# A change to a kernel

A Trainium2 kernel in raw Bass. Each change is traced through the code before it is run; then its result is given, and at the end why.

## The inputs

The reference program's inputs, by name, type and shape:

~~~text
x: float32 [32, 128, 128]
ctx_768: float32 [32, 128, 96]
mask_BxS_bk0: bool [32, 128]
L0_xattn_Wq: float32 [128, 128]
L0_xattn_Wkv: float32 [256, 96]
L0_ffn_router_w: float32 [128, 8]
L0_ffn_router_b: float32 [8]
L0_ffn_w1: float32 [8, 128, 256]
L0_ffn_b1: float32 [8, 256]
L0_ffn_w2: float32 [8, 256, 128]
L0_ffn_b2: float32 [8, 128]
L1_xattn_w_q: float32 [128, 1024]
L1_xattn_w_k: float32 [96, 1024]
L1_xattn_w_v: float32 [96, 1024]
L1_xattn_w_out: float32 [1024, 128]
L1_xattn_b_out: float32 [128]
L1_ffn_w_router: float32 [16, 128]
L1_ffn_gate_up_proj: float32 [16, 128, 512]
L1_ffn_down_proj: float32 [16, 256, 128]
L1_ffn_w_gate: float32 [256, 128]
L1_ffn_w_up: float32 [256, 128]
L1_ffn_w_down: float32 [128, 256]
~~~

## The kernel

This version passes the check below. Parts that the changes do not touch are left out, as marked.

~~~python
import numpy as np
import concourse.bass as bass
from concourse import mybir
from contextlib import ExitStack
F32 = mybir.dt.float32
BF16 = mybir.dt.bfloat16
I32 = mybir.dt.int32
U8 = mybir.dt.uint8
ALU = mybir.AluOpType
ACT = mybir.ActivationFunctionType
AX = mybir.AxisListType
NB = 32
P = 128
DM = 128
DC = 96
NH = 16
QH = 4
# ... lines 18 to 20 left out
CB = DC // 32
UC = NH * D1 // QH
# ... lines 23 to 26 left out
NQD = NB // QH
# ... lines 28 to 118 left out
    return [(name, n) for name, n in order if inside(n)]
def bank_for(name, n, b):
    if b >= LAST:
        return ({"oT0": 2, "oT1": 0, "y": 2} if n == LAST else {"oT0": 0, "oT1": 2, "y": 0})[name]
    if n == 0 and name in ("q0", "q1"):
        return {"q0": 2, "q1": 1}[name]
    return {"q0": 0, "q1": 2, "oT0": 1, "oT1": 2, "y": 2}[name]
def moved_at(b):
    ns = {-2: (0, 1), -1: (), 0: (2, 3)}.get(b, (b + 3,))
    return [n for n in ns if inside(n)]
FILL1, BANK_USES = {}, [0, 0, 0]
for _b in STEPS1:
    for _f in step_fills(_b):
        _k = bank_for(*_f, _b)
        FILL1[_f] = (_k, BANK_USES[_k])
        BANK_USES[_k] += 1
def ranked_at(b):
    if b == LAST:
        return NQD - 2
    q = (b - 2 * QH) // QH
    return q if b % QH == 0 and 0 <= q < NQD - 2 else None
MOVED1 = {b: max(b + 1, 0) for b in STEPS1}
MOVED1[-1] = 0
XMOVE = {n: b for b in STEPS1 for n in moved_at(b)}
STATS_UPFRONT = 3 * QH
ROOTS_AT = {2: 3, 4: 4, 6: 5, 8: 6, 10: 7}
def first_stats(b):
    return b + 1 + sum(b > t for t in (1, 3))
def stats_at(b):
    return [n for n in (2 * b + 12, 2 * b + 13) if 0 <= b and n < NB]
LOAD_WARM, FIRST_WARM, SCATTER_WARM = 8, 3, 20
NWARM, STEP_WARM, TILE_WARM, GAP_WARM = 12, 4, 2, (3, 2, 3, 2)
ENDING, ENDING_WARM = (NB - 2, NB - 1), (3, 3)
NCK = CAP // P
CAPS = CAP + P
NCELL = NCK * E0
NT0 = 2 * NB + E0 - 1
TABLE0 = 4 * (-(-NT0 // 4))
def stored_by_pool(n):
    return n % 2 == 1
def stores_of_tiles(r, n):
    return len(range(r, n, Y0))
SOON_TILES = {0: 2 * E0, 2: 4 * E0, 4: NT0}
# ... lines 162 to 168 stand in the diff
SPILLS = NSPILL // 2
def reloaded(n):
    return SPILLS + (n - 2) // 2 + 1
def ctx_load(n):
    return 16 * ((n - NKV) // 2 + 1)
NT1, TILES1 = NB + E1, NB + E1 - 1
ROUND_UP = 1.5 * 2 ** 23 * P
PAIRED = 4 * LAST - 1
def output_bank(k):
    return 1 if k >= PAIRED and k % 2 else 0
ZROW = E0 * CAPS
RING = 8
SENT = DM + 2
W1 = SENT + DM
SCORE, ID = DM, DM + 1
CAP1 = NB * P + P
ZROW1 = E1 * CAP1
SURPLUS = TILES1 - NB
XRING, YSEMS, XSEMS = NB, 8, 6
DEEP = 4
BEHIND = 3
FIRST_SHARED = 16
LATE = 2 * CB * UC + 2 * CB * P + NH * D1 + NCH * DM
XPARTS = 4
XB = NB // XPARTS
EPARTS = 4
ZR = 4
NFILLS = 3
X0, Y0 = 6, 6
LAG0 = X0 + 4
DRAIN0 = 4
def shared_slot(b):
    return b % 4 if b >= 4 else b % 2
def shared_before(b):
    return b - 4 if b >= 8 else 2 if b >= 6 else b - 2
PADS_READY, LAST_READY, TILES_READY = [NROUNDS + NQD + k for k in range(3)]
FIRST_SENT = 2 * QH + 2
def sent_at(b):
    if b < FIRST_SENT:
        return ()
    if b < LAST - 1:
        return (b - FIRST_SENT,)
    return tuple(range(LAST - 1 - FIRST_SENT + 2 * (b - LAST + 1), LAST + 1 - FIRST_SENT + 2 * (b - LAST + 1)))
# ... lines 212 to 232 left out
def build(nc, a, out):
    ctx = ExitStack()
    with ctx:
        def sb(name, shape, dt=F32):
            return ctx.enter_context(nc.sbuf_tensor(name, shape, dt))
        def sem(name):
            return ctx.enter_context(nc.semaphore(name))
        rows = sb("rows", [P, NB, W1])
        x = rows[:, :, SENT:W1]
        qpadf = rows[:, :, 0:DM].rearrange("p (u j) n -> p u j n", j=QH)
        ident = sb("ident", [P, P])
        identb = sb("identb", [P, P], BF16)
        cmx1 = [sb(f"cmxb{p}", [P, P], BF16) for p in range(2)]
        cT1 = [sb(f"cTb{p}", [P, P], BF16) for p in range(2)]
        sel4 = sb("sel4", [P, QH, P], BF16)
        hm4 = sb("hm4", [P, QH])
        mask8 = sb("mask8", [P, NB], U8)
        mask = sb("mask", [P, NB])
        mhalf = sb("mhalf", [P, NB])
        st1, st2 = [sb(f"st{n}q", [P, 2, 6]) for n in (1, 2)]
        mv1, mv2 = [sb(f"mv{n}q", [P, NB, 2]) for n in (1, 2)]
        ve1, ve2, rp1, rs1, rs2, nb1, nb2 = [sb(n, [P, NB]) for n in ("vea", "veb", "rpa", "rsa", "rsb", "nba", "nbb")]
        table = sb("table", [P, 1])
        einv = sb("einv", [P, QH])
        stA, stF = [[sb(f"st{n}{p}", [P, 6]) for p in range(2)] for n in "AF"]
        mvA, mvF = [sb(f"mv{n}", [P, NB, 2]) for n in "AF"]
        veA, rsA, veF, rstd = [sb(n, [P, NB]) for n in ("veA", "rsA", "veF", "rstd")]
        xrn = [sb(f"xrn{p}", [DM, P]) for p in range(2)]
        wq0 = sb("wq0", [DM, DM])
        wk0 = sb("wk0", [DC, DM])
        wv0 = sb("wv0", [DC, DM])
        late = sb("late", [P, LATE])
        at = [n * CB * UC for n in range(3)]
        wk1, wv1 = [late[:, at[n]:at[n + 1]].rearrange("p (u c) -> p u c", u=CB) for n in range(2)]
        wq1 = late[:, at[2] + 2 * CB * P:LATE - NCH * DM]
        wo1 = late[:, LATE - NCH * DM:LATE].rearrange("p (c d) -> p c d", c=NCH)
        bo1 = sb("bo1", [P, DM])
        xn = [sb(f"xn{p}", [P, DM]) for p in range(2)]
        ctxT = [late[:, at[2] + p * CB * P:at[2] + (p + 1) * CB * P].rearrange("p (u c) -> p u c", u=CB) for p in range(2)]
        va1 = [[sb(f"va1{p}{n}", [P, NH, D1 + 1], BF16) for n in "hl"] for p in range(2)]
        rden = sb("rden", [P, 2, QH])
        with ExitStack() as front_only:
            def fsb(name, shape, dt=F32):
                return front_only.enter_context(nc.sbuf_tensor(name, shape, dt))
            vq = [fsb(f"vq{p}", [P, QH, NH, 32]) for p in range(2)]
# ... lines 278 to 283 stand in the diff
            qpadfb = fsb("qpadfb", [P, 2 * QH, QH, P], BF16)
            oE = [fsb(f"oE{p}", [P, QH * P]) for p in range(2)]
            xqT = fsb("xqT", [DM, QH * P])
            cmx = [fsb(f"cmx{p}", [P, P], BF16) for p in range(2)]
            cT4 = [fsb(f"cT4{p}", [P, P], BF16) for p in range(2)]
            xrTq = fsb("xrTq", [DM, QH * P])
            rdenf = fsb("rdenf", [P, QH, QH])
            o0 = fsb("o0", [P, DM])
        kT, qT = [[sb(f"{n}{p}", [P, NCH, P]) for p in range(2)] for n in ("kTs", "qTs")]
        kTb, qTb = [[sb(f"{n}{p}", [P, NCH, P], BF16) for p in range(2)] for n in ("kTb", "qTb")]
        pT = [sb(f"pT{h}", [P, 2, QH, P]) for h in range(2)]
        ph = [sb(f"ph{h}", [P, 2, QH, P], BF16) for h in range(2)]
        pl = [sb(f"pl{h}", [P, 2, QH, P], BF16) for h in range(2)]
        o1s = sb("o1s", [P, 2 * NH, D1])
        o1 = [o1s[:, p * NH:(p + 1) * NH, :] for p in range(2)]
        oT = sb("oT", [P, NCH, P])
        hT = [sb(f"hT{p}", [P, 2, 2 * P]) for p in range(2)]
        sg = [sb(f"sg{p}", [P, 2, P]) for p in range(2)]
        xsT = [sb(f"xsT{p}", [DM, 2, P]) for p in range(2)]
        gb = [sb(f"gb{r}", [P, DM]) for r in range(RING)]
        sel1 = sb("sel1", [P, NCH, P], BF16)
        wgu = sb("wgu", [DM, 2 * F1])
        wdn = sb("wdn", [P, 2, DM])
        tri = sb("tri", [P, P], BF16)
        ones = sb("ones", [P, P], BF16)
        rw = [sb("rw0", [DM, E0]), sb("rw1", [DM, E1])]
        rb0 = sb("rb0", [P, E0])
        rev = sb("rev", [P, E1])
        base0 = sb("base0", [P, E0])
        region1 = sb("region1", [P, E1])
        past1, padrow = sb("past1", [P, E1]), sb("padrow", [1, E1], I32)
        trowf, trow = sb("trowf", [P, 1]), sb("trow", [1, NT1], I32)
        cellc = sb("cellc", [P, NCELL + 1 + NCK])
        rowno = sb("rowno", [P, 1])
        tiota = sb("tiota", [1, TABLE0])
        unit = sb("unit", [P, NCELL])
        RT = [P, NB, E1]
        lg, wk, oh1, oh2, rk = [sb(n, RT) for n in ("lg", "wk", "oh1", "oh2", "rk")]
        selq1, rkq1 = sb("selq1", [P, QH, E1], BF16), sb("rkq1", [P, QH, E1])
        sumq1, selsum1 = sb("sumq1", [P, E1], BF16), sb("selsum1", [P, E1], BF16)
        ids = sb("ids", [P, NB], I32)
        triw = wk[:, 0:P // E1, :].rearrange("p b e -> p (b e)")
        sel4w = sb("sel4w", [P, QH])
        v1, v2, v3, v4 = [sb(n, [P, NB]) for n in ("v1", "v2", "v3", "v4")]
# ... lines 328 to 351 left out
        wk96, wv96 = [rows[0:DC, n * NCH:(n + 1) * NCH, 0:DM] for n in range(2)]
# ... lines 353 to 378 left out
        sf = ctx.enter_context(nc.psum_tensor("sf", [P, 4, 512], F32))
# ... lines 380 to 382 left out
        bank = [sf[:, n, :] for n in range(4)] + [mf[:, n, :] for n in range(2)] + [of[:, :]]
        cf0, cf = sf[:, 0, 0:P // 2].bitcast(BF16), mf[:, 0, 0:P // 2].bitcast(BF16)
        S1, M1p, J1 = sf[:, 0:2, :], mf, [sf[:, 2, :], sf[:, 3, :], jf[:, :]]
# ... lines 386 to 393 left out
        later_loaded, experts_loaded, weights_loaded = sem("later_loaded"), sem("experts_loaded"), sem("weights_loaded")
# ... lines 395 to 398 left out
        ctxq_in = [sem(f"ctxq_in{p}") for p in range(2)]
# ... lines 400 to 421 left out
            def __init__(self, n):
                self.scattered = sem(f"scattered_{n}")
                self.xs_in = [sem(f"xs_in{n}{p}") for p in range((X0, XSEMS)[n])]
                self.staged = sem(f"staged_{n}")
                self.xt_full = sem(f"xt_full_{n}")
                self.xt_evac = sem(f"xt_evac_{n}")
                self.y_out = [sem(f"y_out{n}{p}") for p in range((Y0, YSEMS)[n])]
                if n == 0:
                    self.h_full, self.h_done = sem("h_full"), sem("h_done")
                    self.y_full, self.y_evac = sem("y_full"), sem("y_evac")
                    self.w_in = sem("w_in")
                    return
                self.scaled = sem("scaled")
                self.w_in = sem("shared_w_in")
                self.g_full = sem("g_full")
                self.sg_done = sem("sg_done")
                self.sh_done = sem("sh_done")
                self.sy_full = sem("sy_full")
                self.sy_done = sem("sy_done")
        M0, M1 = Moe(0), Moe(1)
        class Layer:
            def __init__(self):
                self.ctx_in = [sem(f"ctx_in{p}") for p in range(2)]
                self.pj_full = [sem(f"pj_full{n}") for n in range(3)]
                self.pj_free = [sem(f"pj_free{n}") for n in range(3)]
                self.kf_io, self.v_io = [[sem(f"{n}_io{p}") for p in range(2)] for n in ("kf", "v")]
                self.kb_done = sem("kb_done")
                self.k_full, self.k_free, self.v_full, self.v_free = [sem(n) for n in ("k_full", "k_free", "v_full", "v_free")]
                (self.s_full, self.exp_done, self.m_full, self.max_done, self.c_full, self.c_done, self.moved_full,
                 self.moved_done, self.lg_done, self.pl_done, self.vh_done, self.pv_full,
                 self.pv_free, self.biased) = [sem(n) for n in (
                     "s_full", "exp_done", "m_full", "max_done", "c_full", "c_done", "moved_full", "moved_done",
                     "lg_done", "pl_done", "vh_done", "pv_full", "pv_free", "biased")]
                self.ph_done = [sem(f"ph_done{h}") for h in range(2)]
                self.veA_done, self.rsA_done, self.xn_ready = [sem(n) for n in ("veA_done", "rsA_done", "xn_ready")]
                self.veF_done, self.rsF_done, self.xnF_ready = [sem(n) for n in ("veF_done", "rsF_done", "xnF_ready")]
            def bank_of(self, name, n):
                return FILL1[name, n][0]
            def full(self, eng, name, n):
                eng.wait_ge(self.pj_full[FILL1[name, n][0]], FILL1[name, n][1] + 1)
            def free(self, eng, name, n):
                eng.wait_ge(self.pj_free[FILL1[name, n][0]], FILL1[name, n][1] + 1)
        L1 = Layer()
# ... lines 465 to 471 stand in the diff
                    sp.dma_start(x[:, bs, :], a["x"][:, bs, :]).then_inc(done, 16)
                def quad(n):
                    batches(slice(n * QH, (n + 1) * QH), x_in[n + 1] if n < QH - 1 else x_rest)
                def ctx_quad(n):
                    sp.dma_start(ctxq[n % 2][:, :], a["ctxT"][:, n * QH * P:(n + 1) * QH * P])\
                        .then_inc(ctxq_in[n % 2], 16)
                batches(slice(0, 2), x_in[0])
                batches(slice(2, QH), x_in[1])
                ctx_quad(0)
                quad(1)
                sp.wait_ge(mask_loaded, 16)
                sp.wait_ge(q_loaded, 48)
                quad(2)
                ctx_quad(1)
                for n in range(3, NQD):
                    quad(n)
                def load(pairs, done):
                    for dst, name in pairs:
                        sp.dma_start(dst[(slice(None),) * len(dst.shape)], a[name]).then_inc(done, 16)
                weights = ((wq1, "wq1"), (wk1, "wk1"), (wv1, "wv1"), (wo1, "wo1"))
                late = ((bo1, "bo1"), (rw[1], "rw1"), (rb0, "rb0"), (rev, "rev"), (base0, "base0"), (region1, "region1"), (rowno, "rowno"),
                        (tiota, "tiota"), (ids, "ids"), (rw[0], "rw0"), (triw, "tri"), (cellc, "cellc"))
                zeros = [[(buf, r, min(ZR * P, last - r) // P) for r in range(first, last, ZR * P)]
                         for buf, first, last in ((buf0, 0, ZROW), (buf1, ZROW1, ZROW1 + SURPLUS * P))]
                outputs = [(eo0, r, min(ZR * P, ZROW + P - r) // P) for r in range(0, ZROW + P, ZR * P)]
                assert len(zeros[0]) == NZERO[0] and len(zeros[1]) == NZERO[1] and len(late) == NLATER // 16
                assert len(outputs) == NCLEAR
                at_batches = (2, 3, 4, 5, 6, 7)
                def background(b):
                    if 2 <= b < EPARTS + 2:
                        es = slice((b - 2) * E1 // EPARTS, (b - 1) * E1 // EPARTS)
                        sp.dma_start(gu[:, es, :], a["gu"][:, es, :]).then_inc(experts_loaded, 16)
                    if b == EPARTS + 2:
                        load(((wgu, "wgu"), (wdn, "wdn")), M1.w_in)
                    if b in at_batches:
                        for buf, r, m in zeros[1][at_batches.index(b)::len(at_batches)]:
                            sp.dma_start(buf[r:r + m * P, :].rearrange("(p m) d -> p m d", p=P), zero[:, 0:m, :])\
                                .then_inc(zeroed[1], 16)
                def ctx_batch(b):
                    sp.dma_start(ctxT[b % 2][:, :, :], a["ctxP"][:, b, :, :]).then_inc(L1.ctx_in[b % 2], 16)
                def keep_keys(i):
                    p, flat = i % 2, "p c n -> p (c n)"
                    sp.wait_ge(L1.k_free, 2 * i + 2)
# ... lines 515 to 534 left out
                            .then_inc(L1.v_io[n % 2], 16)
                load(((zero, "zero"),), zero_loaded)
                load(late, later_loaded)
                def spread_quad(n):
                    p, us = n % 2, slice(QH * (n % 2), QH * (n % 2) + QH)
                    sp.wait_ge(j_free, J_USE["q", n] + 1)
                    if n == 1:
                        sp.wait_ge(qpad_clear, 2)
                    if n >= 2:
                        sp.wait_ge(mf_full, 2 * QH * (n - 1))
                        sp.wait_ge(sf_full, 4 * QH * (n - 1))
                    for to, src, done in ((qpadfb, qTqb, qpadfb_in), (qpadf, qTq, qpadf_in)):
                        for j in range(QH):
                            sp.dma_start(to[j::QH, us, j, :], src[p][j::QH, :].rearrange("p (u n) -> p u n", u=QH))\
                                .then_inc(done[p], 16)
                for n in range(1, NQD):
                    spread_quad(n)
                    if n + 1 < NQD:
                        sp.wait_ge(j_full, J_USE["v", n - 1] + 1)
                        if n == 1:
                            sp.wait_ge(o_full, O_USE["k", 0] + 1)
                        else:
                            sp.wait_ge(j_full, J_USE["k", n - 1] + 1)
                        ctx_quad(n + 1)
                    if n == 1:
                        sp.wait_ge(zero_loaded, 16)
                    if n <= NFILLS:
                        for buf, r, m in zeros[0][n - 1::NFILLS]:
                            sp.dma_start(buf[r:r + m * P, :].rearrange("(p m) d -> p m d", p=P), zero[:, 0:m, 0:DM])\
                                .then_inc(zeroed[0], 16)
                    else:
                        m = n - NFILLS - 1
                        for buf, r, k in outputs[m::NQD - NFILLS - 1]:
                            sp.dma_start(buf[r:r + k * P, :].rearrange("(p m) d -> p m d", p=P), zero[:, 0:k, 0:DM])\
                                .then_inc(cleared, 16)
                        load(weights[m:m + 1], weights_loaded)
                        load(((w1r, "w1"), (w2r, "w2"), (b2r, "b2"))[m:m + 1], M0.w_in)
                sp.wait_ge(j_full, J_USE["v", NQD - 2] + 1)
                sp.wait_ge(j_full, J_USE["k", NQD - 2] + 1)
                ctx_quad(0)
                sp.wait_ge(j_full, J_USE["v", NQD - 1] + 1)
                sp.wait_ge(j_full, J_USE["k", NQD - 1] + 1)
                ctx_quad(1)
# ... lines 578 to 583 stand in the diff
                                   for way in ("in", "out")]
                def row_of(way, registers, t, limit):
                    if t % 4 == 0:
                        sp.load(registers[t // 4 % 2], tiles0[0:1, way, t:t + 4])
                    return sp.snap(registers[t // 4 % 2][t % 4], min_val=0, max_val=limit)
                def fetch_tile(t):
                    if t == 0:
                        sp.wait_ge(tiles_ready, 3)
                        sp.wait_ge(sf_full, 4 * NB)
                        sp.wait_ge(M0.scattered, 16 * 2 * NB)
                    need(sp, M0.xt_full, t - X0 + 1)
                    row = row_of(1, row_in, t, ZROW - P)
                    sp.dma_start(xs[t % X0], buf0[bass.ds(row, P), :]).then_inc(M0.xs_in[t % X0], 16)
                def store_tile(n):
                    if stored_by_pool(n):
                        return
                    if n == 0:
                        sp.wait_ge(cleared, 16 * NCLEAR)
                    sp.wait_ge(M0.y_evac, n + 1)
                    row = row_of(2, row_out, n, ZROW + TABLE0 * P)
                    sp.dma_start(eo0[bass.ds(row, P), :], ysb[n % Y0]).then_inc(M0.y_out[n % Y0], 16)
                for t in range(NT0 + LAG0):
                    if t < NT0:
                        fetch_tile(t)
                    if t >= LAG0:
                        store_tile(t - LAG0)
                ctx_batch(NKV)
                ctx_batch(NKV + 1)
                reload_keys(2)
                for b in range(1, NB):
                    if 2 <= b + 1 < NKV:
                        reload_values(b + 1)
                    if 2 <= b + 2 < NKV:
                        reload_keys(b + 2)
                    if NKV + 2 <= b + 1 < NB:
                        sp.wait_ge(L1.v_full, b)
                        ctx_batch(b + 1)
                    background(b - LIGHT)
                def pad_experts():
                    sp.wait_ge(slots_ready, PADS_READY)
                    for e in range(PADS_SP):
                        if e % 4 == 0:
                            sp.load(row_out[e // 4 % 2], padrow[0:1, e:e + 4])
                        row = sp.snap(row_out[e // 4 % 2][e % 4], min_val=0, max_val=ZROW1 - P)
                        sp.dma_start(buf1[bass.ds(row, P), :].rearrange("(p m) d -> p m d", m=ZR), zero[0:P // ZR, :, :]).then_inc(zeroed[1], 16)
                def experts_down(k):
                    es = slice(k * E1 // EPARTS, (k + 1) * E1 // EPARTS)
# ... lines 631 to 633 left out
                    if k == EPARTS - 1:
                        L1.full(sp, "y", LAST)
                    sp.dma_start(down1[:, es, :, :], a["dn"][:, es, :, :]).then_inc(weights_loaded, 16)
# ... lines 637 to 653 left out
                for k in range(EPARTS):
# ... lines 655 to 671 left out
            def _(pool):
# ... lines 673 to 734 left out
                def front():
# ... lines 736 to 740 left out
                    for b in STEPS:
                        if b == QH:
                            pool.wait_ge(later_loaded, NLATER)
# ... lines 744 to 893 left out
            def _(pe):
# ... lines 895 to 899 left out
                def fill_front(what, n):
                    p = n % 2
                    if (what, n) == ("k", 0):
                        pe.wait_ge(k_loaded, 16)
                        pe.wait_ge(ctxq_in[0], 16)
                        nc.tensor.matmul(of[:, :], wk0[:, :], ctxq[0][:, :], start=True, stop=True).then_inc(o_full, 1)
# ... lines 906 to 921 left out
                    elif what == "k":
                        pe.wait_ge(ctxq_in[p], 16 * (n // 2 + 1))
                        last = nc.tensor.matmul(jf[:, :], wk0[:, :], ctxq[p][:, :], start=True, stop=True)
                    else:
                        pe.wait_ge(ctxq_in[p], 16 * (n // 2 + 1))
                        for u in range(QH):
                            last = nc.tensor.matmul(jf[:, u * P:(u + 1) * P], ctxq[p][:, u * P:(u + 1) * P], wv0[:, :],
                                                    start=True, stop=True)
                    last.then_inc(j_full, 1)
                def scores(b):
# ... lines 932 to 934 left out
                    else:
                        pe.wait_ge(qpadf_in[q % 2], NPADS * ((q + 1) // 2))
                    need(pe, expf_done, 2 * b)
                    pe.wait_ge(cf_done, b + 1)
                    for c in range(QH):
                        rows = slice(32 * c, 32 * c + 32)
                        nc.tensor.matmul(sf[:, c, :], kTq[q % 2][rows, u * P:(u + 1) * P], qpadf[rows, s, :, :],
# ... lines 942 to 944 left out
                    for j in range(QH):
                        for c in range(QH):
                            rows = slice(32 * c, 32 * c + QH)
                            last = nc.tensor.matmul(sf[:, c, j * P:(j + 1) * P], sel4[rows, j, :], cT4[p][rows, :],
# ... lines 949 to 951 left out
                def coarse(b, half):
                    q, u, s = b // QH, b % QH, b % (2 * QH)
                    if half == 0:
# ... lines 955 to 957 left out
                        else:
                            pe.wait_ge(j_free, J_USE["k", q] + 1)
                            pe.wait_ge(qpadfb_in[q % 2], NPADS * ((q + 1) // 2))
# ... lines 961 to 963 left out
                    for j in range(QH):
                        for c in range(2):
                            rows = slice(64 * half + 32 * c, 64 * half + 32 * c + 32)
# ... lines 967 to 971 left out
                    need(pe, expf_done, 2 * (b - 1) + 1)
                    nc.tensor.transpose(cf0, cmx[b % 2][:, :], identb[:, :]).then_inc(cf_full, 1)
                def values(b):
                    p, q, u = b % 2, b // QH, b % QH
                    pe.wait_ge(j_free, J_USE["v", q] + 1)
                    pe.wait_ge(expf_done, 2 * b + 2)
                    need(pe, o_free, O_USE["pv", b])
                    for j in range(QH):
                        for c in range(QH):
                            h = QH * c + j
                            last = nc.tensor.matmul(of[32 * c:32 * c + 32, j * P:(j + 1) * P], vq[q % 2][:, u, h, :],
                                                    pTf[p][:, h, :], start=True, stop=True)
                    last.then_inc(o_full, 1)
                def logits_front(n):
                    pe.wait_ge(o_free, O_USE["lg", n])
                    if rows_beside(n):
                        pe.wait_ge(j_free, J_USE["rT", n] + 1)
                    for u in range(QH):
                        last = nc.tensor.matmul(of[:, u * E0:(u + 1) * E0], xrTq[:, u * P:(u + 1) * P], rw[0][:, :],
                                                start=True, stop=True)
                    last.then_inc(o_full, 1)
                def warm_coarse(n):
                    pe.wait_ge(maxf_done, 2 * NB)
                    for _ in range(n):
                        nc.tensor.matmul(mf[:, 0, :], ones[:, :], ones[:, :].unsqueeze(1).broadcast_to([P, QH, P]),
                                         start=True, stop=True)
                def rank_front(r):
                    nb = len(round_batches(r))
                    flat = selq[:, 0:nb, :].rearrange("p b e -> p (b e)")
                    pe.wait_ge(sel_ready, r + 1)
                    need(pe, o_free, O_USE["rank", r])
                    nc.tensor.matmul(of[:, 0:nb * E0], tri[:, :], flat, start=True, stop=False)
                    for j in range(1, nb):
                        nc.tensor.matmul(of[:, j * E0:nb * E0], ones[:, :], flat[:, 0:(nb - j) * E0], start=False, stop=False)
                    last = nc.tensor.matmul(of[:, 0:nb * E0], ones[:, :], selsum[:, :].unsqueeze(1).broadcast_to([P, nb, E0]),
                                            start=False, stop=True)
                    if r == NROUNDS - 1:
                        nc.tensor.matmul(of[:, nb * E0:(nb + 1) * E0], ones[:, :], selsum[:, :], start=True, stop=False)
                        for j in range(nb):
                            last = nc.tensor.matmul(of[:, nb * E0:(nb + 1) * E0], ones[:, :], flat[:, j * E0:(j + 1) * E0],
                                                    start=False, stop=(j == nb - 1))
                    last.then_inc(o_full, 1)
                def cells_across():
# ... lines 1015 to 1031 stand in the diff
                    n = KVS[i]
                    if (i, half) == (0, 0):
# ... lines 1034 to 1040 stand in the diff
                def output_across(n):
                    pe.wait_ge(o_free, O_USE["pv", n] + 1)
                    need(pe, j_free, J_USE["oT", n])
                    for j in range(QH):
                        last = nc.tensor.transpose(jf[:, j * P:(j + 1) * P], oE[n % 2][:, j * P:(j + 1) * P], ident[:, :])
                    last.then_inc(j_full, 1)
                def rows_across(n):
                    pe.wait_ge(xn2_done, (n + 1) * QH)
                    if rows_beside(n):
                        pe.wait_ge(j_free, J_USE["rT", n])
                    else:
                        need(pe, o_free, O_USE["rT", n])
                    ps, full = (jf, j_full) if rows_beside(n) else (of, o_full)
                    for u in range(QH):
                        last = nc.tensor.transpose(ps[:, u * P:(u + 1) * P], xna0[:, n * QH + u, :], ident[:, :])
                    last.then_inc(full, 1)
                def front():
                    for b in STEPS:
                        due = front_quads(b)
                        if b == -3:
                            warm(GAP_WARM[0], bank[3])
                        if b == -2:
                            warm(GAP_WARM[1], bank[3])
                            coarse(0, 0)
                            warm(GAP_WARM[2], bank[3])
                            fill_front(*due["fill"])
                            coarse(0, 1)
                            warm(GAP_WARM[3], bank[3])
                        if b == -1:
                            fill_front(*due["fill"])
                            pe.wait_ge(const_done, 14)
                            coarse_across(0)
                            coarse(1, 0)
                        if within_batches(b):
                            scores(b)
                        if b == 0:
                            coarse(1, 1)
                            warm(STEP_WARM)
                            coarse(2, 0)
                            coarse_across(1)
                            fill_front(*due["fill"])
                            coarse(2, 1)
                        if b == ENDING[0]:
                            warm_coarse(ENDING_WARM[0])
# ... lines 1085 to 1135 left out
                def keys(n):
                    banks = [mf[:, 0, :], mf[:, 1, :], sf[:, 2, :], sf[:, 3, :]]
                    pe.wait_ge(L1.ctx_in[n % 2], ctx_load(n))
                    pe.wait_ge(L1.moved_done, MOVED1[n - 2] + 1)
                    if n == NKV:
# ... lines 1141 to 1144 left out
                    for c in range(2):
                        for u in range(CB):
                            for i in range(QH):
                                rr = slice(32 * i, 32 * i + 32)
                                last = nc.tensor.matmul(banks[i][:, c * P:(c + 1) * P], wk1[rr, u, c * P:(c + 1) * P],
                                                        ctxT[n % 2][rr, u, :], start=(u == 0), stop=(u == CB - 1))
                    last.then_inc(L1.k_full, 1)
                def values_of(n):
# ... lines 1153 to 1157 left out
                    for u in range(CB):
                        for i in range(QH):
                            rr = slice(32 * i, 32 * i + 32)
                            last = nc.tensor.matmul(sf[:, i, 0:UC], ctxT[n % 2][rr, u, :], wv1[rr, u, :],
                                                    start=(u == 0), stop=(u == CB - 1))
                    last.then_inc(L1.v_full, 1)
                def keys_there(b, h):
                    if b < 2:
                        pe.wait_ge(L1.k_free, 2 * NKV)
                    elif b < NKV:
# ... lines 1168 to 1170 left out
                def coarse_keys_there(b, h):
                    if b < 2:
                        pe.wait_ge(coarse_kept, NKV - NSPILL)
                    elif b < NKV:
# ... lines 1175 to 1180 left out
                def score_products(b, h):
# ... lines 1182 to 1184 left out
                    if h == 0 and b >= NKV:
# ... lines 1186 to 1216 left out
                def weigh(b, g):
                    p, h = b % 2, g // 2
                    pe.wait_ge(L1.pl_done, 4 * b + g + 1)
                    if b < 2:
                        pe.wait_ge(L1.v_free, 2 * NKV)
                    elif b < NKV:
# ... lines 1223 to 1260 left out
                def attention():
# ... lines 1262 to 1279 left out
                    for b in range(1, LAST):
# ... lines 1281 to 1303 left out
                        if NKV <= b + 2 < NB:
# ... lines 1305 to 1343 left out
                def tile_down(t):
                    i = PLACE["tile", t]
                    if t == 0:
                        pe.wait_ge(slots_ready, TILES_READY)
                        pe.wait_ge(weights_loaded, NWEIGHTS + 16 * EPARTS)
# ... lines 1349 to 1423 left out
                def body(t):
# ... lines 1425 to 1432 left out
                    if within(t - 2, NT0):
                        n = t - 2
                        if n == 0:
                            pe.wait_ge(M0.w_in, 48)
                            pe.wait_ge(L1.v_free, 2 * NKV - 2)
# ... lines 1438 to 1444 left out
                    if within(t - 4, NT0):
                        n = t - 4
                        e = pe.snap(expert0[n // 4 % 3][n % 4], min_val=0, max_val=E0 - 1)
                        if n == 0:
                            pe.wait_ge(L1.v_free, 2 * NKV)
                            pe.wait_ge(L1.k_free, 2 * NKV)
# ... lines 1451 to 1479 left out
                for i in range(4, NKV):
                    for half in range(2):
                        values_ahead(i, half)
                    if i == 4:
                        cells_across()
                    for half in range(2):
                        keys_ahead(i, half)
# ... lines 1487 to 1498 left out
            def _(act):
# ... lines 1500 to 1542 left out
                def exponential_front(b, half):
                    act.wait_ge(sf_full, 4 * b + 2 * half + 2)
                    nc.scalar.activation(pTf[b % 2][:, 8 * half:8 * half + 8, :], sf[:, 2 * half:2 * half + 2, :],
# ... lines 1546 to 1609 left out
                def take_keys(n):
                    p, n2 = n % 2, "p (b c) n -> p b (c n)"
                    act.wait_ge(L1.k_full, n + 1)
                    for c, ps in ((0, mf[:, :, 0:UC]), (4, sf[:, 2:4, 0:UC])):
# ... lines 1614 to 1625 left out
                def values_ahead(i):
                    act.wait_ge(L1.v_full, i + 1)
                    need(act, L1.v_io[i % 2], 32 * (i // 2))
                    for u in range(2):
                        nc.scalar.copy(va1[i % 2][0][:, 8 * u:8 * u + 8, 0:D1],
                                       sf[:, 2 * (i % 2) + u, :].rearrange("p (h d) -> p h d", d=D1)).then_inc(L1.vh_done, 1)
                def take_values(n):
                    act.wait_ge(L1.v_full, n + 1)
                    for u in (2, 0):
                        nc.scalar.copy(va1[n % 2][0][:, 4 * u:4 * u + 8, 0:D1].rearrange("p (b h) d -> p b h d", b=2),
                                       sf[:, u:u + 2, 0:UC].rearrange("p b (h d) -> p b h d", d=D1)).then_inc(L1.vh_done, 1)
# ... lines 1637 to 1664 left out
                def attention():
# ... lines 1666 to 1675 left out
                    for b in range(1, LAST):
# ... lines 1677 to 1679 left out
                        if b + 1 < NKV:
# ... lines 1681 to 1692 left out
                        if b + 2 < NKV:
                            make_coarse(b + 2, 0)
                        if NKV <= b + 2 < NB:
# ... lines 1696 to 1706 left out
                def stage_weights(t):
                    if t == 0:
                        act.wait_ge(slots_ready, TILES_READY)
                        act.wait_ge(experts_loaded, NEXPERTS)
# ... lines 1711 to 1784 left out
                for i in range(3, NKV):
                    if i == NKV - 1:
# ... lines 1787 to 1796 left out
            def _(dve):
# ... lines 1798 to 1810 left out
                def coarse_max(b, half):
                    dve.wait_ge(mf_full, 2 * b + half + 1)
                    if half == 0 and b >= 2:
                        dve.wait_ge(cf_full, b - 1)
                    if half == 0 and b < 2:
                        dve.wait_ge(const_done, 14)
                    to = cmx[b % 2][:, 64 * half:64 * half + 64].rearrange("p (c r) -> p c r", c=2)[:, :, 0:QH]
# ... lines 1818 to 1833 left out
                def begin_first(r):
                    bs = round_batches(r)
                    nb, c = len(bs), slice(bs[0], bs[-1] + 1)
                    if r == 0:
                        dve.wait_ge(later_loaded, NLATER)
# ... lines 1839 to 2042 left out
                def low_values(n):
                    for k, u in enumerate((2, 0)):
# ... lines 2045 to 2047 left out
                        nc.vector.tensor_tensor(lo, sf[:, u:u + 2, 0:UC].rearrange("p b (h d) -> p b h d", d=D1), hi,
# ... lines 2049 to 2052 left out
                def low_ahead(i):
                    for u in range(2):
                        hi, lo = [va1[i % 2][part][:, 8 * u:8 * u + 8, 0:D1] for part in range(2)]
                        dve.wait_ge(L1.vh_done, 2 * i + u + 1)
                        nc.vector.tensor_tensor(lo, sf[:, 2 * (i % 2) + u, :].rearrange("p (h d) -> p h d", d=D1), hi,
# ... lines 2058 to 2088 left out
                def choose_expert(q):
                    tt, c, w = nc.vector.tensor_tensor, slice(QH * q, QH * q + QH), wk[:, 0:QH, :]
                    rv = rev[:, :].unsqueeze(1).broadcast_to([P, QH, E1])
                    dve.wait_ge(L1.lg_done, QH * q + QH)
                    link(nc.vector.reduce_max(v1[:, c], lg[:, c, :], AX.X))
                    link(tt(w, lg[:, c, :], v1[:, c].unsqueeze(2).broadcast_to([P, QH, E1]), ALU.is_equal))
                    link(tt(w, w, rv, ALU.mult))
                    link(nc.vector.reduce_max(bestq[:, 0:QH], w, AX.X))
                    link(tt(oh1[:, c, :], rv, bestq[:, 0:QH].unsqueeze(2).broadcast_to([P, QH, E1]), ALU.is_equal))
                    nc.vector.tensor_scalar(selq1[:, :, :], oh1[:, c, :], 1.0, None, ALU.mult).then_inc(sel_ready, 1)
# ... lines 2099 to 2105 left out
                    link(nc.vector.reciprocal(rows[:, c, SCORE], v2[:, c]))
                    nc.vector.tensor_scalar(slot[2][:, c], v3[:, c], 0.0, None, ALU.add).then_inc(slots_ready, 1)
                def keep_ranks(q):
                    tt, c = nc.vector.tensor_tensor, slice(QH * q, QH * q + QH)
                    dve.wait_ge(L1.lg_done, QH * q + (5 if q == NQD - 2 else 6))
                    make_slots1(q, rkq1[:, :, :])
                    with nc.allow_low_precision("whole numbers up to 32"):
                        link(nc.vector.reduce_sum(sumq1[:, :], selq1[:, :, :].rearrange("p b e -> p e b"), AX.X))
                    link(tt(selsum1[:, :], selsum1[:, :], sumq1[:, :], ALU.add))
                def add_output(n):
                    L1.full(dve, "y", n)
                    dve.wait_ge(L1.biased, n + 1)
                    nc.vector.tensor_tensor(x[:, n, :], x[:, n, :], J1[L1.bank_of("y", n)][:, 0:DM], ALU.add)\
                        .then_inc(L1.pj_free[L1.bank_of("y", n)], 1)
                def attention():
                    normal_before(2)
                    normal_before(3)
                    half_max(0, 0)
                    half_max(0, 1)
                    half_max(1, 0)
                    high_half(0, 0)
                    half_max(1, 1)
                    high_half(0, 1)
                    combine(4)
                    stats_before(4)
                    aggregate_before(4)
                    evacuate(0, 0)
                    combine(5)
                    evacuate(0, 1)
                    normal_before(4)
                    for b in range(1, LIGHT):
                        evacuate(b - 1, 2)
                        half_max(b + 1, 0)
                        evacuate(b - 1, 3)
                        stats_before(b + 4)
                        aggregate_before(b + 4)
                        if inside(b - 2):
                            normal_after(b - 2)
                        evacuate(b, 0)
                        half_max(b + 1, 1)
                        high_half(b, 1)
                        evacuate(b, 1)
                        combine(b + 5)
                        add_output(b - 1)
                        stats_after(b - 1)
                        aggregate_after(b - 1)
                        if ranked_at(b - 1) is not None:
                            keep_ranks(ranked_at(b - 1))
                        normal_before(b + 4)
                        if b == 3:
                            nc.vector.tensor_copy(rows[:, :, ID].bitcast(I32), ids[:, :])
                    for b in range(LIGHT, LAST):
                        half_max(b + 1, 0)
                        evacuate(b - 1, 2)
                        high_half(b, 0)
                        if inside(b + 4):
                            stats_before(b + 4)
                            aggregate_before(b + 4)
                        evacuate(b - 1, 3)
                        half_max(b + 1, 1)
                        evacuate(b, 0)
                        high_half(b, 1)
                        normal_after(b - 2)
                        low_values(b + 1)
                        evacuate(b, 1)
                        add_output(b - 1)
                        stats_after(b - 1)
                        aggregate_after(b - 1)
                        if b % QH == 3 and 0 <= (b - 7) // QH:
                            choose_expert((b - 7) // QH)
                        if ranked_at(b - 1) is not None:
                            keep_ranks(ranked_at(b - 1))
                        if inside(b + 5):
                            combine(b + 5)
                        if inside(b + 4):
                            normal_before(b + 4)
                def product(i):
                    dve.wait_ge(M1.sg_done, i + 1)
                    need(dve, M1.sy_full, i - DEEP + 1)
                    nc.vector.tensor_tensor(hT1[i % DEEP], sgs[i % DEEP],
                                            gs_bank[shared_slot(i)][:, 2 * P:4 * P].rearrange("p (c n) -> p c n", c=2),
                                            ALU.mult).then_inc(M1.sh_done, 1)
                def scale(t):
                    dve.wait_ge(M1.xs_in[t % XSEMS], 16 * (t // XSEMS + 1))
                    nc.vector.tensor_scalar(xs1[t % XRING][:, 0:DM], xs1[t % XRING][:, 0:DM],
                                            xs1[t % XRING][:, SCORE:SCORE + 1], None, ALU.mult).then_inc(M1.scaled, 1)
                def add_shared(b):
                    i = PLACE["batch", b]
                    dve.wait_ge(M1.sy_full, i + 1)
                    nc.vector.tensor_tensor(x[:, b, :], x[:, b, :], unit_bank(i), ALU.add).then_inc(M1.sy_done, 1)
                def keep_output(t):
                    i = PLACE["tile", t]
# ... lines 2198 to 2235 left out
                def drain():
                    choose_expert(NQD - 2)
# ... lines 2238 to 2333 left out
                def body(t):
# ... lines 2335 to 2345 left out
                    for m, at in enumerate(SUMS_AT):
                        if t in (at, at + 1):
                            combine_with(m, t - at)
                        if t == at + 2:
                            stats_before(m)
                        if t == at + 3:
# ... lines 2352 to 2375 left out
                for i in range(4, NKV):
                    low_ahead(i)
                    if i == NKV - 1:
# ... lines 2379 to 2388 left out
def kernel(x, ctx_768, mask_BxS_bk0, L0_xattn_Wq, L0_xattn_Wkv, L0_ffn_router_w, L0_ffn_router_b, L0_ffn_w1,
# ... lines 2390 to 2402 left out
    ctx = np.asarray(ctx_768).transpose(2, 0, 1).reshape(DC, NB * P)
    heads_inside = np.arange(P).reshape(QH, QH, D0).transpose(0, 2, 1).reshape(P)
    arrays = {
        "x": lay(x.transpose(1, 0, 2)),
        "ctxT": lay(ctx),
# ... lines 2408 to 2416 left out
        "wk96": lay(np.asarray(L1_xattn_w_k).reshape(DC, NCH, P)),
        "wv96": lay(np.asarray(L1_xattn_w_v).reshape(DC, NCH, P)),
# ... lines 2419 to 2451 left out
~~~

## The check

Each version is built for the chip and then run in the instruction-level simulator with its race detector on. The run must end, and the outputs must be finite and agree with the reference within bounds. A version can fail by a data race, a semaphore race, a deadlock, NaN or inf, wrong values, a read of memory that it has not written, or a refusal by the build. The simulator fills memory that was never written with NaN and refuses most reads of bytes that still belong to an earlier tile.

## Change 1, to the kernel above

~~~diff
--- before.py
+++ after.py
@@ -162,7 +162,7 @@
 SUMS_AT = (30, 36, 49, 55)
 FIRST_NORMS = {38: 0, 43: 1}
 WEIGHTS_AT = 12
-KVS = (2, 3, 4, 5, 6, 7, 0, 1)
+KVS = (2, 3, 4, 5, 6, 7, 8, 9, 0, 1)
 NKV = len(KVS)
 NSPILL = NKV - 2
 LIGHT = NKV - 1
@@ -278,6 +278,7 @@
             pTf = [fsb(f"pTf{p}", [P, NH, P]) for p in range(2)]
             xq = [fsb(f"xq{p}", [P, QH, DM]) for p in range(2)]
             ctxq = [fsb(f"ctxq{p}", [DC, QH * P]) for p in range(2)]
+            ctxe = fsb("ctxe", [DC, (NKV - 2 * QH) * P])
             qTq = [fsb(f"qTq{p}", [P, QH * P]) for p in range(2)]
             kTq = [fsb(f"kTq{p}", [P, QH * P]) for p in range(2)]
             kTqb = [fsb(f"kTqb{p}", [P, QH * P], BF16) for p in range(2)]
@@ -465,7 +466,7 @@
         NZERO = (-(-ZROW // (ZR * P)), -(-SURPLUS // ZR))
         NCLEAR = -(-(ZROW + P) // (ZR * P))
         with nc.Block(no_gpsimd_drain=True) as block:
-            NLATER, NEXPERTS, NWEIGHTS, NPADS = 16 * 12, 16 * EPARTS, 16 * 6, 16 * QH
+            NLATER, NEXPERTS, NWEIGHTS, NPADS = 16 * 12, 16 * EPARTS, 16 * 7, 16 * QH
             @block.sync
             def _(sp):
                 def batches(bs, done):
@@ -578,6 +579,7 @@
                 sp.wait_ge(sf_full, 4 * (NB - QH))
                 for dst, name in ((wk96, "wk96"), (wv96, "wv96")):
                     sp.dma_start(dst, a[name]).then_inc(weights_loaded, 16)
+                sp.dma_start(ctxe[:, :], a["ctxT"][:, 2 * QH * P:NKV * P]).then_inc(weights_loaded, 16)
                 for i in range(NSPILL):
                     keep(i)
                 row_in, row_out = [[[sp.alloc_register(f"row_{way}{k}{u}") for u in range(4)] for k in range(2)]
@@ -1015,17 +1017,21 @@
                     pe.wait_ge(cells_ready, 1)
                     pe.wait_ge(o_free, O_USE["cells"])
                     nc.tensor.matmul(of[0:1, 0:P], cell, ident[:, :], start=True, stop=True).then_inc(o_full, 1)
+                def ahead_context(n):
+                    k, at = (n % QH, ctxq[n // QH]) if n < 2 * QH else (n - 2 * QH, ctxe)
+                    return at[:, k * P:(k + 1) * P]
                 def keys_ahead(i, half):
                     n = KVS[i]
                     if (i, half) == (0, 0):
                         pe.wait_ge(weights_loaded, NWEIGHTS)
                         pe.wait_ge(maxf_done, 2 * NB)
                     if half == 0:
-                        pe.wait_ge(ctxq_in[n // QH], 16 * (NQD // 2 + 1))
+                        if n < 2 * QH:
+                            pe.wait_ge(ctxq_in[n // QH], 16 * (NQD // 2 + 1))
                         need(pe, L1.k_free, 2 * i)
                     for c in range(4 * half, 4 * half + 4):
                         last = nc.tensor.matmul(mf[:, half, (c % 4) * P:(c % 4 + 1) * P], wk96[:, c, :],
-                                                ctxq[n // QH][:, (n % QH) * P:(n % QH + 1) * P], start=True, stop=True)
+                                                ahead_context(n), start=True, stop=True)
                     if half == 1:
                         last.then_inc(L1.k_full, 1)
                 def values_ahead(i, half):
@@ -1034,7 +1040,7 @@
                         pe.wait_ge(expf_done, 2 * NB)
                     if half == 0:
                         need(pe, L1.v_free, 2 * i - 2)
-                    last = nc.tensor.matmul(sf[:, 2 * (i % 2) + half, :], ctxq[n // QH][:, (n % QH) * P:(n % QH + 1) * P],
+                    last = nc.tensor.matmul(sf[:, 2 * (i % 2) + half, :], ahead_context(n),
                                             wv96[:, 4 * half:4 * half + 4, :], start=True, stop=True)
                     if half == 1:
                         last.then_inc(L1.v_full, 1)
~~~

### Trace

1. Hunks in order.
 - `KVS` grows from 8 to 10 entries, so NKV = 10, NSPILL = 8, LIGHT = 9 and SPILLS = 4. This reaches every bound written with those names.
 - New SBUF tensor `ctxe` [96, 256] F32 in `front_only`, between `ctxq` and `qTq`.
 - `NWEIGHTS` goes from 96 to 112.
 - SP issues one more DMA, `ctxe` from `ctxT` columns 1024 to 1280, on `weights_loaded`.
 - `ahead_context(n)` picks `ctxq` or `ctxe`; `keys_ahead` skips the `ctxq_in` wait for n >= 8.
 - `values_ahead` uses the same helper; banks sf 2*(i%2)+half are unchanged.

2. Count of `weights_loaded`. `load(weights[m:m + 1], weights_loaded)` gives 4 × 16, wk96 and wv96 give 32, and `ctxe` gives 16: 112 in all. `pe.wait_ge(weights_loaded, NWEIGHTS)` at (0, 0) needs all seven DMAs in full. `experts_down` adds to it later, and its part 3 sits behind `L1.full(sp, "y", LAST)`; lines 631 to 633 are left out. `tile_down` waits for `NWEIGHTS + 16 * EPARTS`, which scales. The count closes.

3. Who writes `ctxe` before its read, and is the operand legal? For n = 8, `ahead_context` gives columns 0:128; for n = 9, 128:256. The DMA fills 256 columns on 96 partitions, and `wk96` has the same 96 partitions. Reads happen at i = 6 and 7, after the PE passed the `NWEIGHTS` wait at i = 0. An SBUF moving or stationary operand of 128 columns is legal. The missing `ctxq_in` wait is covered by `weights_loaded`.

4. Does the extra 1024 B push the front's tensors into a tensor that lives beside them? The tensors after the `with` reuse the front's bytes. From the start of the front, in bytes per partition: vq 16384, pTf to 32768, xq to 36864, ctxq to 40960, ctxe to 41984, qTq to 46080, kTq to 50176, kTqb to 52224, qpadfb to 60416, oE to 64512, xqT to 66560, cmx to 67072, cT4 to 67584, xrTq to 69632, rdenf to 69696, o0 to 70208.
 With NCH = 8, D1 = 64 and F1 = 256 (read off the 8-chunk, 8-head and two-chunk loops), the later set runs: kT and qT to 16384, kTb and qTb to 24576, pT to 32768, ph to 36864, pl to 40960, o1s to 49152, oT to 53248, hT to 57344, sg to 59392, xsT to 61440, gb to 65536, sel1 to 67584, wgu to 69632, wdn to 70656, then `tri`. `tri` and `ones` are used by the front. The front ends at 70208, which is 448 B below `tri`, so they stay clear.

5. Who overwrites `ctxe`? Its bytes 40960 to 41984 fall at the start of `o1s`, which layer-1 attention fills after `weigh`. The PE runs the ahead products first, and their completion is carried by `k_full` and `v_full`. `sel1` now lies over xqT, cmx and cT4; its writer is left out. The newly covered xqT is used earlier on the PE than the last scores from cT4, which `sel1` already covered. No failure is shown here.

6. Parity and spill. KVS[i] = i + 2 for i = 0..7, then KVS[8] = 0 and KVS[9] = 1, so n % 2 = i % 2 throughout. `need(act, L1.v_io[i % 2], 32 * (i // 2))` at i = 8 asks for 128, matching four spills of that parity at 32 each, provided the left-out lines give two DMAs apiece. `reloaded(9)` = 4 + 3 + 1 = 8. `ctx_load(10)` = 16, and `ctx_batch(NKV)` writes `ctxT[0]` once before it. These hold on the printed lines.

7. SP background. `background(b - LIGHT)` with b up to 31 reaches 22. The largest needed argument is 6, at b = 15. All parts are still issued.

8. The vector engine's `attention` is split at LIGHT. Old split: `range(1, 7)` and `range(7, LAST)`. New split: `range(1, 9)` and `range(9, LAST)`. Batches 7 and 8 therefore move from the second body to the first. Do the bodies do the same work?
 - The first has no `low_values`. Batches 8 and 9 are now reloaded, and `low_ahead` made their low parts before the spill; the second starts with `low_values(10)` at b = 9. This part is consistent.
 - The second has `if b % QH == 3 and 0 <= (b - 7) // QH: choose_expert((b - 7) // QH)`. The first has no such line.

9. Trips of that condition. Old: b = 7 gives `choose_expert(0)`, b = 11 gives 1, and so on to b = 27 with 5; `drain` starts with `choose_expert(NQD - 2)` = 6. New: b = 7 now runs in the first body, so quad 0 is never chosen there. The second body's first hit is b = 11, with q = 1. Could another printed place make up for it? `drain` begins at quad 6, and the code before the first loop has no `choose_expert`. Quad 0 is lost.

10. What waits on quad 0? `choose_expert` ends with `selq1 ... .then_inc(sel_ready, 1)`, so `sel_ready` is one short from there on. `ranked_at(8)` = (8 - 8) // 4 = 0, so at b = 9 the vector engine runs `keep_ranks(0)`. Its first wait is `dve.wait_ge(L1.lg_done, QH * 0 + 6)`, followed by `make_slots1(0, rkq1)`. It reads `rkq1` and `selq1`, neither of them filled for this quad.
 The layer-1 rank product and its evacuation are in left-out lines. The front's form is `pe.wait_ge(sel_ready, r + 1)`. `selq1` is one buffer reused per quad, so the layer-1 product needs the same handshake.

11. Following the stall. The PE's rank product for quad 0 waits for a `sel_ready` value that only `choose_expert(0)` would have raised. The next increment is at b = 11 on the vector engine, behind `keep_ranks(0)` at b = 9. The wait for 6 logits, two beyond quad 0, fits a rank copy placed before that logit evacuation in the ACT queue. VectorE and ScalarE are strict FIFO, and matmuls start in program order, as the Trainium skill says on PSUM's engine queues. So the vector engine waits for `lg_done`, that waits for the PE, and the PE waits for `sel_ready`.

12. Could a value fault come first? If the rank product did not wait, unwritten `selq1` would reach the PE and the finding would be G or E. At the latest, a wait for the final count of `sel_ready` would never be met, being one short. The front's handshake and the single `selq1` buffer make the stall the first event.

13. Forecast. The new loads, counts, parities and overlay (448 B to spare) close. The fault is that LIGHT = 9 moves b = 7 out of the only loop body that calls `choose_expert`, so quad 0's increment of `sel_ready` never comes. This holds on every schedule. A hang in layer-1 attention around batch 9 is expected; a read of unwritten `selq1` is the lesser possibility.

Verdict before the run: it deadlocks (chance of passing: 3 in 100).

### Result

The version deadlocked.

~~~text
DeadlockException: Deadlock detected!
simulate(): machine quiescent with 20 timeline(s) still parked — deadlock:
  core 0 I-10085: parked on SemWait { wait: SyncWait { sync_type: semaphore, id: 240, ant_name: Some("pl_done"), wait_mode: sem_ge_imm, wait_value: Some(33), wait_reg: None }, receive_overhead_ns: 12 }
  core 0 I-1208: parked on SemWait { wait: SyncWait { sync_type: semaphore, id: 229, ant_name: Some("v_full"), wait_mode: sem_ge_imm, wait_value: Some(11), wait_reg: None }, receive_overhead_ns: 0 }
  core 0 I-18561: parked on SemWait { wait: SyncWait { sync_type: semaphore, id: 218, ant_name: Some("pj_full2"), wait_mode: sem_ge_imm, wait_value: Some(25), wait_reg: None }, receive_overhead_ns: 8 }
  core 0 I-23373: parked on SemWait { wait: SyncWait { sync_type: semaphore, id: 242, ant_name: Some("pv_full"), wait_mode: sem_ge_imm, wait_value: Some(33), wait_reg: None }, receive_overhead_ns: 7 }
[cut]
~~~

## Trying a fix

Step 9 found it: no `choose_expert(0)`. PE `weigh(8, 0)` waits for `pl_done` 33, DVE `evacuate(8, 0)` likely for `pv_full` 33, SP for `v_full` 11. Likely a cut timeline waits for quad 0's `sel_ready` before `pl_done`; the light body needs the call at b = 7.

~~~diff
--- before.py
+++ after.py
@@ -2156,4 +2156,6 @@
                         stats_after(b - 1)
                         aggregate_after(b - 1)
+                        if b % QH == 3 and 0 <= (b - 7) // QH:
+                            choose_expert((b - 7) // QH)
                         if ranked_at(b - 1) is not None:
                             keep_ranks(ranked_at(b - 1))
~~~

The first body now chooses quad 0 at b = 7, after `aggregate_after(6)` as before; b = 3 gives quad -1 and is skipped. Quads 1 to 5 keep their places, so `sel_ready` regains its count ahead of `keep_ranks(0)`. No space changes. The risk is that the cut waiter is another one, or that batches 7 and 8 meet a different order in left-out ACT or Pool lines, or a later race that the stall hid. Chance of passing: 77 in 100.

The patched version passed the check.

The run confirms that quad 0's missing choice was the fault, in the simulator alone; the patched version was not run on a chip. The patch cures it: the skipped work and its `sel_ready` increment are back, and it gives up nothing of the change. The link from `sel_ready` to `pl_done` was a guess at left-out lines, and the pass does not show which engine waited between them.

## Why change 1 failed

The deciding rule comes from the code: each quad must be chosen once, whichever loop body runs its batch. In the passing kernel LIGHT = 7 kept b = 7 in the second body, the one that held the call. A chip would likely hang too, since the Trainium skill's page on debugging hangs lists unsatisfiable semaphore waits first; not run.

The trace in hindsight. The forecast was right. Step 9 decided it, by listing the trips of the condition. Step 11 is false where it says "the vector engine waits for `lg_done`" and "the PE waits for `sel_ready`": the message parks the PE on `pl_done`, and the vector engine likely stopped in batch 8, before `keep_ranks(0)` at b = 9. Steps 10 to 12 rested on left-out lines and on the front's handshake as an analogy. The result settles step 12's doubt: the stall came before any read of unwritten `selq1` was reported. The patched version keeps the loads, the overlay and the spill counts of steps 2 to 7, so those closings stand in the simulator.

To carry over. When a constant that splits a loop into two bodies moves, list for each conditional call in either body the trips that change body, and check that its work and its semaphore increment still happen once each.
